# A change to a kernel

A Trainium2 kernel in raw Bass. Each change is traced through the code before it is run; then its result is given, and at the end why.

## The inputs

From the reference program:

~~~python
kernel_name = 'mk_flamingo_gated_d4_seqx_r8_5fb62d'
~~~

The reference program's inputs, by name, type and shape:

~~~text
x: float32 [4, 256, 256]
itok_BxS_13_99985: int32 [4, 256]
ctx_2048: float32 [4, 256, 256]
mask_Bx1xSxS_fk0: float32 [4, 1, 256, 256]
g_xattn: float32 [4]
g_ffn: float32 [4]
L0_ffn_gate_w: float32 [32, 256]
L0_ffn_Wg: float32 [32, 256, 96]
L0_ffn_Wu: float32 [32, 256, 96]
L0_ffn_Wd: float32 [32, 96, 256]
L0_ffn_cWg: float32 [16, 256, 128]
L0_ffn_cWu: float32 [16, 256, 128]
L0_ffn_cWd: float32 [16, 128, 256]
L1_xattn_Wq: float32 [256, 256]
L1_xattn_bq: float32 [256]
L1_xattn_Wkv: float32 [256, 512]
L1_xattn_bkv: float32 [512]
L1_xattn_Wp: float32 [256, 256]
L1_xattn_bp: float32 [256]
L1_ffn_gate_weight: float32 [128, 256]
L1_ffn_gate_up_proj: float32 [48, 192, 256]
L1_ffn_down_proj: float32 [48, 256, 96]
L1_ffn_old_to_new: int32 [128]
L2_xattn_Wq: float32 [256, 256]
L2_xattn_Wk: float32 [256, 256]
L2_xattn_Wv: float32 [256, 256]
L2_xattn_Wo: float32 [256, 256]
L2_xattn_gate: float32 [1, 32, 1, 1]
L2_ffn_gate_w: float32 [2, 256]
L2_ffn_w_gate: float32 [2, 1024, 256]
L2_ffn_w_up: float32 [2, 1024, 256]
L2_ffn_w_down: float32 [2, 256, 1024]
L3_ffn_w_gate: float32 [256, 8]
L3_ffn_w_gate_up: float32 [8, 256, 256]
L3_ffn_w_down: float32 [8, 128, 256]
L3_ffn_w_sh_gate_up: float32 [256, 1024]
L3_ffn_w_sh_down: float32 [512, 256]
~~~

## The kernel

This version passes the check below. Parts that the changes do not touch are left out, as marked.

~~~python
from contextlib import ExitStack
import numpy as np
import concourse.bass as bass
from concourse import mybir
F32 = mybir.dt.float32
F16 = mybir.dt.float16
I16 = mybir.dt.int16
I32 = mybir.dt.int32
ALU = mybir.AluOpType
ACT = mybir.ActivationFunctionType
AX = mybir.AxisListType
RMAX = bass.bass_isa.ReduceOp.max
P = 128
D = 256
KT = D // P
B, S = 4, 256
T = B * S
NT = T // P
HALF = 512
# ... lines 20 to 50 left out
HPG = 4
L2_HEADS, L2_DIM = 16, 16
L2_GROUPS = L2_HEADS // HPG
L2_UNITS = HPG * NT
L4_HEADS, L4_DIM = 32, 8
L4_GROUPS = L4_HEADS // HPG
L4_UNITS = HPG * B
AW_COLS = {"l2q": 0, "l2k": 256, "l2v": 512, "l2p": 768, "l4q": 1024, "l4k": 1280, "l4v": 1536, "l4o": 1792}
AWN = 2048
def build(nc, w_blocks, w_router, w_attn, x_in, ctxt, tok_ids, mask, g_all, l2_bias_rows, l2_bias_v,
          l4_gate, o2n_col, o2n_row, k_sel, k_rope, k_ident, k_ident16, k_tri, k_iota, out):
    ctx = ExitStack()
    with ctx:
        def sb(name, shape, dt=F32):
            return ctx.enter_context(nc.sbuf_tensor(name, shape, dt))
        def sem(name):
            return ctx.enter_context(nc.semaphore(name))
        s2_all = ctx.enter_context(nc.psum_tensor("s2_all", [P, 4, 512], F32))
        bank = [s2_all[:, i, :] for i in range(4)]
        s2 = [s2_all[:, 2 * i:2 * i + 2, :].rearrange("p a k -> p (a k)") for i in range(2)]
# ... lines 71 to 75 left out
        xt_hi = sb("xt_hi", [P, KT, T], F16)
        xt_lo = sb("xt_lo", [P, KT, T], F16)
        c_hi = sb("c_hi", [P, KT, T], F16)
        c_lo = sb("c_lo", [P, KT, T], F16)
# ... lines 80 to 87 left out
        cwt = sb("cwt", [P, T], F16)
        ffbuf = sb("ffbuf", [P, 3 * T])
        silu = ffbuf[:, 0:T].rearrange("p (s c) -> p s c", s=2)
        gated = ffbuf[:, T:2 * T].rearrange("p (s c) -> p s c", s=2)
        hid = ffbuf[:, 2 * T:3 * T].rearrange("p (s c) -> p s c", s=2)
        hid_hi = sb("hid_hi", [P, 2, HALF], F16)
        hid_lo = sb("hid_lo", [P, 2, HALF], F16)
        ident = sb("ident", [P, P])
        ident16 = sb("ident16", [P, P], F16)
        zeros16 = sb("zeros16", [P, HALF], F16)
# ... lines 98 to 112 left out
        small = sb("small", [P, 8, P])
        region = sb("region", [P, 6 * NT * D])
        R = NT * D
        ctxf = region[:, 0:R].rearrange("p (k t) -> p k t", k=KT)
        awf = region[:, R:3 * R].rearrange("p (k n) -> p k n", k=KT)
        rwf = region[:, 3 * R:3 * R + KT * ROUTER_COLS].rearrange("p (k n) -> p k n", k=KT)
        LGW = P + 8
        logits = region[:, 0:NT * LGW].rearrange("p (t e) -> p t e", t=NT)
        replaced = region[:, NT * LGW:2 * NT * LGW].rearrange("p (t e) -> p t e", t=NT)
        expo = region[:, 2 * NT * LGW:2 * NT * LGW + NT * P].rearrange("p (t e) -> p t e", t=NT)
        o = 2 * NT * LGW + NT * P
        old3 = region[:, o:o + NT * 3 * P // 2].bitcast(F16).rearrange("p (a t e) -> p a t e", a=3, t=NT)
        o += NT * 3 * P // 2
        old3t = region[:, o:o + 3 * T // 2].bitcast(F16).rearrange("p (a t) -> p a t", a=3)
        o += 3 * T // 2
        picks = region[:, o:o + NT * KEPT // 2].bitcast(F16).rearrange("p (t e) -> p t e", t=NT)
        o += NT * KEPT // 2
        keep = region[:, o:o + P]
        drop = region[:, o + P:o + 2 * P]
        o2n_r = region[:, o + 2 * P:o + 3 * P].bitcast(I32)
        o2n_c = region[:, o + 3 * P:o + 3 * P + 1].bitcast(I32)
        o2n_f = region[:, o + 3 * P + 1:o + 3 * P + 2]
        iota = region[:, o + 3 * P + 2:o + 3 * P + 2 + KEPT]
        o += 3 * P + 2 + KEPT
        o2n_map = region[:, o:o + KEPT // 2].bitcast(F16)
        o += KEPT // 2
        tri = region[:, o:o + P].bitcast(F16)
        o += P
        new_w = region[:, o:o + NT * KEPT].rearrange("p (t e) -> p t e", t=NT)
        q6 = region[:, 0:R]
        e6 = region[:, R:2 * R]
        ctx6 = region[:, 2 * R:3 * R]
        xq6 = region[:, 3 * R:3 * R + R // 2].bitcast(F16).rearrange("p (t d) -> p t d", t=NT)
        qn = region[:, 0:R].rearrange("p (t d) -> p t d", t=NT)
        kn = region[:, R:2 * R].rearrange("p (t d) -> p t d", t=NT)
        akn = region[:, 2 * R:3 * R].rearrange("p (t d) -> p t d", t=NT)
        tmp = region[:, 3 * R:4 * R].rearrange("p (t d) -> p t d", t=NT)
        vt = region[:, 2 * R:3 * R].rearrange("p (k t) -> p k t", k=KT)
        vint = region[:, 3 * R:3 * R + R // 2].bitcast(F16).rearrange("p (k t) -> p k t", k=KT)
        v16 = region[:, 4 * R:4 * R + R // 2].bitcast(F16).rearrange("p (t d) -> p t d", t=NT)
        vn = [region[:, (8 + n) * (R // 2):(9 + n) * (R // 2)].bitcast(F16).rearrange("p (t d) -> p t d", t=NT)
              for n in range(4)]
        on = xn
        bias_rows = sb("bias_rows", [P, 3, D])
        bias_v = sb("bias_v", [P, KT])
        rope = sb("rope", [P, 2, 2, L4_DIM])
        gate4 = sb("gate4", [P, L4_HEADS])
        ag = sb("ag", [P, 16 * T], F16)
        staging = [[ag[:, (3 * s + n) * T:(3 * s + n + 1) * T].rearrange("p (t h c) -> p t h c", t=NT, h=HPG)
                    for s in range(2)] for n in range(3)]
        turned = [[ag[:, (6 + 3 * s + n) * T:(7 + 3 * s + n) * T] for n in range(3)] for s in range(2)]
        v2_st = ag[:, 15 * T:16 * T].rearrange("p (s t c) -> p s t c", s=2, t=NT)
# ... lines 165 to 175 stand in the diff
                   for s in range(2)]
        block = ctx.enter_context(nc.Block())
        s_const = sem("s_const")
        s_map = sem("s_map")
        s_l2in = sem("s_l2in")
        s_l4in = sem("s_l4in")
        s_out = sem("s_out")
        s_setup = sem("s_setup")
        s_setup_act = sem("s_setup_act")
        s_v = sem("s_v")
        s_a = sem("s_a")
        s_gset = sem("s_gset")
        s_g = sem("s_g")
        ln_var = sem("ln_var")
        ln_std = sem("ln_std")
        ln_xn = sem("ln_xn")
        xt_ps = sem("xt_ps")
        xt_h = sem("xt_h")
        xt_l = sem("xt_l")
        w_land = [sem(f"w_land{j}") for j in range(RING)]
        w_split = sem("w_split")
        blk_done = sem("blk_done")
        s_gu = sem("s_gu")
        s_cw = sem("s_cw")
        s_silu = sem("s_silu")
        s_gated = sem("s_gated")
        s_hid = sem("s_hid")
        s_hh = sem("s_hh")
        s_hl = sem("s_hl")
        s_sel = sem("s_sel")
        s_logit = sem("s_logit")
        s_rexp_in = sem("s_rexp_in")
        s_rexp = sem("s_rexp")
        s_ws = sem("s_ws")
        s_cwt_ps = sem("s_cwt_ps")
        s_cwt = sem("s_cwt")
        m_old = sem("m_old")
        m_oldt = sem("m_oldt")
        m_oldc = sem("m_oldc")
        m_new = sem("m_new")
        m_pick = sem("m_pick")
        m_cum = sem("m_cum")
        a2_q = sem("a2_q")
        a2_k = sem("a2_k")
        a2_v = sem("a2_v")
        a2_qe = sem("a2_qe")
        a2_vt = sem("a2_vt")
        a2_vi = sem("a2_vi")
        a2_vtp = sem("a2_vtp")
# ... lines 225 to 252 left out
        def _(sp):
# ... lines 254 to 257 left out
            sp.dma_start(ident[:, :], k_ident).then_inc(s_const, 16)
# ... lines 259 to 280 left out
        def _(pool):
# ... lines 282 to 306 left out
            def attention2():
# ... lines 308 to 310 left out
                def stage(g, s, peeled):
                    c = bass.ds(g * 64, 64)
                    qv = qn[:, :, c].rearrange("p t (h d) -> p t h d", h=HPG)
                    kv = kn[:, :, c].rearrange("p t (h d) -> p t h d", h=HPG)
# ... lines 315 to 322 left out
                    nc.gpsimd.tensor_copy(scale_g[s], scales[:, :, :, bass.ds(g * HPG, HPG)])
# ... lines 324 to 329 left out
                with pool.Fori(1, L2_GROUPS // 2) as pair:
                    for s in range(2):
                        stage(pair * 2 + s, s, False)
            def attention4():
                pool.wait_ge(a4_ready, 1)
                for a_, v in enumerate((VS, 0.0, AVS, 0.0)):
                    m = nc.gpsimd.memset(v4_st[:, :, a_, :, :], v)
                m.then_inc(G[4, "free"], 1)
                pool.wait_ge(G[4, "free"], 1)
                def stage(g, s, peeled):
# ... lines 340 to 346 left out
                    for dst, src, hi, lo in st:
                        v = src[:, :, c].rearrange("p t (h d) -> p t h d", h=HPG)
# ... lines 349 to 352 left out
                    for dst, src, hi, lo in st:
                        v = src[:, :, c].rearrange("p t (h d) -> p t h d", h=HPG)
                        for o_ in lo:
                            nc.gpsimd.tensor_tensor(dst[:, :, :, o_:o_ + 8], v, dst[:, :, :, 0:8], ALU.subtract)
                    for a_, src in enumerate(vn):
                        m = nc.gpsimd.tensor_copy(
                            v4_st[:, s, a_, :, :].rearrange("p t (h c) -> p t h c", h=HPG)[:, :, :, 0:L4_DIM],
                            src[:, :, c].rearrange("p t (h d) -> p t h d", h=HPG))
# ... lines 361 to 363 left out
                with pool.Fori(1, L4_GROUPS // 2) as pair:
                    for s in range(2):
                        stage(pair * 2 + s, s, False)
            for l in range(NLAYERS):
# ... lines 368 to 373 left out
                if l == 6:
                    pool.wait_ge(f6_wmax, 1)
                    nc.gpsimd.partition_all_reduce(small[:, 1, 0:16], small[:, 0, 0:16], P, RMAX).then_inc(f6_all, 1)
        @block.tensor
        def _(pe):
            def mm3(outp, pairs, first=True, last=True):
                steps = [(a, c) for a, b, c, d in pairs] + [(a, d) for a, b, c, d in pairs] + \
                        [(b, c) for a, b, c, d in pairs]
                for n, (lhs, rhs) in enumerate(steps):
                    m = nc.tensor.matmul(outp, lhs, rhs, start=(first and n == 0),
                                         stop=(last and n == len(steps) - 1), skip_group_check=True)
                return m
            def transpose_xn(l):
                n = XT_ORDER.index(l)
                for b in range(4):
                    k, h = b // 2, b % 2
                    pe.wait_ge(ln_xn, l * NT + 4 * h + 4)
                    for j in range(4):
                        m = nc.tensor.transpose(bank[b][:, j * P:(j + 1) * P],
                                                xn[:, 4 * h + j, k * P:(k + 1) * P], ident[:, :])
# ... lines 394 to 411 left out
            def map_experts():
# ... lines 413 to 418 left out
                for i in range(NT):
                    t = slice(i * P, (i + 1) * P)
                    c = slice(i * KEPT, (i + 1) * KEPT)
# ... lines 422 to 426 left out
                for i in range(NT):
                    c = slice(i * KEPT, (i + 1) * KEPT)
# ... lines 429 to 432 left out
            def ffn(l):
                first, blocks = FFN[l]
                it0, it1 = first // RING, (first + blocks) // RING
                def gate_up(it, k, fresh):
# ... lines 437 to 441 left out
                    for a in range(2):
                        pairs = [(w_hi[:, s, (2 * a + kk) * P:(2 * a + kk + 1) * P],
                                  w_lo[:, s, (2 * a + kk) * P:(2 * a + kk + 1) * P],
                                  xt_hi[:, kk, h * HALF:(h + 1) * HALF],
                                  xt_lo[:, kk, h * HALF:(h + 1) * HALF]) for kk in range(KT)]
                        m = mm3(bank[2 * h + a][:, :], pairs)
                    m.then_inc(s_gu, 1)
                def combine(it, k):
# ... lines 450 to 453 left out
                    nc.tensor.matmul(bank[2 * h][:, :], w, cwt[:, h * HALF:(h + 1) * HALF],
                                     start=True, stop=True, skip_group_check=True).then_inc(s_cw, 1)
                def down(it, k):
                    s, h = k // 2, k % 2
                    pe.wait_ge(s_hl, it * UNITS + (k + 1))
                    for t in range(4):
                        i = 4 * h + t
                        pair = (hid_hi[:, h, t * P:(t + 1) * P], hid_lo[:, h, t * P:(t + 1) * P],
                                w_hi[:, s, 2 * D:3 * D], w_lo[:, s, 2 * D:3 * D])
                        m = mm3(bank[4 + i // 2][:, (i % 2) * D:(i % 2 + 1) * D], [pair], first=False, last=False)
                    m.then_inc(blk_done, 1)
                for b in range(4, 8):
                    nc.tensor.matmul(bank[b][:, :], zeros16[:, 0:P], zeros16[:, :], start=True, stop=True,
                                     skip_group_check=True)
# ... lines 468 to 493 left out
            def output_projection(l, name):
                parts = {2: L2_GROUPS, 4: 2 * L4_GROUPS}[l]
                pe.wait_ge(G[l, "free"], parts + 1)
                for b in range(4):
                    k, h = b // 2, b % 2
                    for j in range(4):
                        m = nc.tensor.transpose(bank[b][:, j * P:(j + 1) * P],
                                                on[:, 4 * h + j, k * P:(k + 1) * P], ident[:, :])
# ... lines 502 to 504 left out
            def attention2():
# ... lines 506 to 509 left out
                for b in range(4):
                    c, h = b // 2, b % 2
                    pairs = [(aw_hi[:, k, w0 + c * P:w0 + (c + 1) * P], aw_lo[:, k, w0 + c * P:w0 + (c + 1) * P],
                              c_hi[:, k, h * HALF:(h + 1) * HALF], c_lo[:, k, h * HALF:(h + 1) * HALF])
# ... lines 514 to 533 left out
                def scores(g, s, v):
                    r, i = 32 * (v // NT), v % NT
                    for h in range(2):
                        m = nc.tensor.matmul(bank[2 * (v % 2) + h][:, :], turned[s][0][r:r + 32, i * P:(i + 1) * P],
                                             turned[s][1][r:r + 32, h * HALF:(h + 1) * HALF], start=True, stop=True)
# ... lines 539 to 546 left out
                def values(g, s, v):
                    h, i = v // NT, v % NT
                    pe.wait_ge(*evacuated2(g, v))
                    for k in range(NT):
                        m = nc.tensor.matmul(bank[6][:, i * 64 + h * 16:i * 64 + (h + 1) * 16],
                                             p2_t[:, v % 2, k * P:(k + 1) * P], v2_st[:, s, k, h * 16:(h + 1) * 16],
                                             start=(k == 0), stop=(k == NT - 1), skip_group_check=True)
                    m.then_inc(G[2, "pv"], 1)
                def pair_of_groups(pair, first, last):
                    for s in range(2):
                        g, prev = pair * 2 + s, pair * 2 + (s - 1)
                        alone = first and s == 0
                        ends = last and s == 1
                        for v in range(L2_UNITS):
                            pe.wait_ge(G[2, "exp"], g * L2_UNITS + (v + 1))
                            if v + 2 < L2_UNITS:
                                scores(g, s, v + 2)
                            elif not ends:
                                if v + 2 == L2_UNITS:
                                    pe.wait_ge(G[2, "te"], g * 2 + 4)
                                scores(g + 1, 1 - s, v + 2 - L2_UNITS)
                            turn(g, v, alone)
                            if v == 1:
                                pe.wait_ge(G[2, "free"], g + 1)
                            if v:
                                values(g, s, v - 1)
                            elif not alone:
                                values(prev, 1 - s, L2_UNITS - 1)
                            if not ends and v in (8, 16):
                                turn_group(g + 1, 1 - s, v // 8 - 1)
                for n in range(2):
                    turn_group(0, 0, n)
                pe.wait_ge(G[2, "te"], 2)
                scores(0, 0, 0)
                scores(0, 0, 1)
                pair_of_groups(0, True, False)
                if L2_GROUPS > 4:
                    with pe.Fori(1, L2_GROUPS // 2 - 1) as pair:
                        pair_of_groups(pair, False, False)
                pair_of_groups(L2_GROUPS // 2 - 1, False, True)
                values(L2_GROUPS - 1, 1, L2_UNITS - 1)
                output_projection(2, "l2p")
            def attention4():
                project(x_tile, 0, "l4q", a4_p)
                project(x_tile, 4, "l4k", a4_p)
                pe.wait_ge(a4_ed, 1)
                project(x_tile, 0, "l4v", a4_p)
                pe.wait_ge(a4_e, 1)
                project(c_tile, 4, "l4k", a4_p)
                pe.wait_ge(a4_ed, 2)
                project(c_tile, 0, "l4v", a4_p)
                def turn_group(g, s, c, start):
                    if c == 0:
                        pe.wait_ge(G[4, "staged"], g + 1)
                    if start and c == 2:
                        pe.wait_ge(G[4, "te"], 1)
                    if not start:
                        pe.wait_ge(G[4, "te"], g * 3 + c)
                    for i in range(NT):
                        m = nc.tensor.transpose(bank16[7 - (c % 2 if start else 0)][:, i * P:(i + 1) * P],
                                                staging[c][s][:, i, :, :].rearrange("p h c -> p (h c)"),
# ... lines 608 to 644 stand in the diff
                    for s in range(2):
                        g, prev = pair * 2 + s, pair * 2 + (s - 1)
                        alone = first and s == 0
                        ends = last and s == 1
                        for u in range(L4_UNITS):
                            pe.wait_ge(G[4, "exp"], g * L4_UNITS + (u + 1))
                            if u + 2 < L4_UNITS:
                                scores(g, s, u + 2)
                            elif not ends:
                                scores(g + 1, 1 - s, u + 2 - L4_UNITS)
                            turn(g, u, alone)
                            if u == 1 and not alone:
                                pe.wait_ge(G[4, "free"], g * 2)
                            if u == 2:
                                pe.wait_ge(G[4, "free"], g * 2 + 1)
                            if u == L4_UNITS // 2 + 1 and not ends:
                                pe.wait_ge(G[4, "te"], g * 3 + 6)
                            if u:
                                values(g, s, u - 1)
                            elif not alone:
                                values(prev, 1 - s, L4_UNITS - 1)
                            if not ends and u in (2, 4, 6):
                                turn_group(g + 1, 1 - s, u // 2 - 1, False)
                for c in range(3):
                    turn_group(0, 0, c, True)
                pe.wait_ge(G[4, "te"], 3)
                scores(0, 0, 0)
                scores(0, 0, 1)
                pair_of_groups(0, True, False)
                with pe.Fori(1, L4_GROUPS // 2 - 1) as pair:
                    pair_of_groups(pair, False, False)
                pair_of_groups(L4_GROUPS // 2 - 1, False, True)
                values(L4_GROUPS - 1, 1, L4_UNITS - 1)
                output_projection(4, "l4o")
            def fp8_gemm():
                pe.wait_ge(f6_xq, 1)
                for k in range(KT):
                    for i in range(NT):
                        m = nc.tensor.transpose(bank16[k][:, i * P:(i + 1) * P], xq6[:, i, k * P:(k + 1) * P],
                                                ident16[:, :])
                m.then_inc(f6_tp, 1)
                pe.wait_ge(f6_tc, 1)
                pe.wait_ge(f6_wq, 1)
                for i in range(NT):
                    b = i // 2
                    for k in range(KT):
                        m = nc.tensor.matmul(bank[i][:, k * D:(k + 1) * D], xt_hi[:, k, i * P:(i + 1) * P],
                                             xt_lo[:, k, b * D:(b + 1) * D], start=True, stop=True,
                                             skip_group_check=True)
# ... lines 694 to 713 left out
        def _(act):
# ... lines 715 to 717 left out
            def transpose_xn(l):
                n = XT_ORDER.index(l)
                for b in range(4):
                    act.wait_ge(xt_ps, 4 * n + b + 1)
                    nc.scalar.activation(xt_hi[:, b // 2, (b % 2) * HALF:(b % 2 + 1) * HALF], bank[b][:, :],
                                         ACT.Copy, scale=XS).then_inc(xt_h, 1)
            def router(l):
# ... lines 725 to 727 left out
                nc.scalar.activation(expo[:, :, 0:ne], expo[:, :, 0:ne], ACT.Exp).then_inc(s_rexp, 1)
# ... lines 729 to 749 left out
            def output_projection(l):
                for b in range(4):
                    act.wait_ge(G[l, "ot"], b + 1)
                    k, c = b // 2, slice((b % 2) * HALF, (b % 2 + 1) * HALF)
                    nc.scalar.activation(xt_hi[:, k, c], bank[b][:, :], ACT.Identity,
                                         scale=small[:, 3, 64 + k:65 + k] if l == 2 else CS).then_inc(G[l, "oh"], 1)
            def attention2():
                for b in range(4):
                    act.wait_ge(a2_v, b + 1)
                    c, h = b // 2, b % 2
                    nc.scalar.activation(vt[:, c, h * HALF:(h + 1) * HALF], bank[b][:, :], ACT.Identity,
# ... lines 761 to 773 left out
                def pair_of_groups(pair, first, last):
                    for s in range(2):
                        g, prev = pair * 2 + s, pair * 2 + (s - 1)
                        alone = first and s == 0
                        ends = last and s == 1
                        for v in range(L2_UNITS):
# ... lines 780 to 783 left out
                            nc.scalar.activation(p2[:, v % 2, :], s2[v % 2], ACT.Exp,
                                                 bias=small[:, 1, s * L2_UNITS + v:s * L2_UNITS + v + 1],
                                                 scale=scale_g[s][:, 0, i, h:h + 1],
                                                 accum_out=small[:, 2, s * L2_UNITS + v:s * L2_UNITS + v + 1]
                                                 ).then_inc(G[2, "exp"], 1)
                            if v % 4 == 0 and v:
                                evacuate(g, v - 1)
                            elif v == 0 and not alone:
                                evacuate(prev, L2_UNITS - 1)
                            if not ends and v in (10, 18):
                                copy_group(g + 1, 1 - s, v // 8 - 1)
                for n in range(2):
                    copy_group(0, 0, n)
                pair_of_groups(0, True, False)
                if L2_GROUPS > 4:
                    with act.Fori(1, L2_GROUPS // 2 - 1) as pair:
                        pair_of_groups(pair, False, False)
                pair_of_groups(L2_GROUPS // 2 - 1, False, True)
                evacuate(L2_GROUPS - 1, L2_UNITS - 1)
                output_projection(2)
            def attention4():
                act.wait_ge(ln_xn, 4 * NT + 1)
                act.dma_start(mask_sb, mask).then_inc(a4_mask, 16)
                nc.scalar.activation(gate4[:, :], gate4[:, :], ACT.Tanh).then_inc(a4_gate, 1)
                def out(b0, dst, scale, n):
                    act.wait_ge(a4_p, n)
                    for b in range(4):
                        m = nc.scalar.activation(dst[:, 2 * b:2 * b + 2, :].rearrange("p t d -> p (t d)"),
                                                 bank[b0 + b][:, :], ACT.Copy, scale=scale)
                    m.then_inc(a4_e, 1)
                out(4, kn, XW, 2)
                out(0, vn[0], XW * VS, 3)
                out(4, akn, CW * KS, 4)
                out(0, vn[2], CW * AVS, 5)
                def copy_group(g, s, c, start):
                    act.wait_ge(G[4, "tp"], g * 3 + (c + 1))
                    nc.scalar.activation(turned[s][c], bank16[7 - (c % 2 if start else 0)][:, :],
                                         ACT.Copy).then_inc(G[4, "te"], 1)
                def evacuate(g, u, alone):
                    if not (alone and u < 2):
                        act.wait_ge(G[4, "pv"], g * L4_UNITS + (u - 1))
                    for a_ in range(2):
                        act.wait_ge(G[4, "pt"], g * (2 * L4_UNITS) + (2 * u + 1 + a_))
                        nc.scalar.activation(p4_hi[:, u % 2, a_ * HALF:(a_ + 1) * HALF], bank[4 + a_][:, :],
                                             ACT.Copy).then_inc(G[4, "ev_a"], 1)
                def pair_of_groups(pair, first, last):
                    for s in range(2):
                        g, prev = pair * 2 + s, pair * 2 + (s - 1)
                        alone = first and s == 0
                        ends = last and s == 1
                        for u in range(L4_UNITS):
                            act.wait_ge(G[4, "nb"], g * L4_UNITS + (u + 1))
# ... lines 836 to 846 stand in the diff
                            if u:
                                evacuate(g, u - 1, alone)
                            elif not alone:
                                evacuate(prev, L4_UNITS - 1, False)
                            if not ends and u in (3, 5, 7):
                                copy_group(g + 1, 1 - s, u // 2 - 1, False)
                for c in range(3):
                    copy_group(0, 0, c, True)
                pair_of_groups(0, True, False)
                with act.Fori(1, L4_GROUPS // 2 - 1) as pair:
                    pair_of_groups(pair, False, False)
                pair_of_groups(L4_GROUPS // 2 - 1, False, True)
                evacuate(L4_GROUPS - 1, L4_UNITS - 1, False)
                output_projection(4)
            def fp8_gemm():
                act.wait_ge(ln_xn, 6 * NT + 1)
                act.dma_start(ctx6.rearrange("p (k t) -> p k t", k=KT), ctxt).then_inc(f6_ctx, 16)
                act.wait_ge(f6_tp, 1)
                for k in range(KT):
                    m = nc.scalar.activation(xt_hi[:, k, :], bank16[k], ACT.Copy)
                m.then_inc(f6_tc, 1)
            act.wait_ge(s_const, 16 * LOADS)
            nc.scalar.activation(g_tanh[:, :], g_raw[:, :], ACT.Tanh).then_inc(s_setup_act, 1)
            nc.scalar.activation(c_hi[:, :, :], ctxf, ACT.Copy, scale=CS).then_inc(s_setup_act, 1)
            nc.scalar.activation(aw_hi[:, :, :], awf, ACT.Copy, scale=WS).then_inc(s_setup_act, 1)
            nc.scalar.activation(rw_hi[:, :, :], rwf, ACT.Copy, scale=WS).then_inc(s_setup_act, 1)
            for l in range(NLAYERS):
                norm(l)
                if l in FFN:
                    first, blocks = FFN[l]
                    act.dma_start(sel[:, 0:blocks * P], k_sel[:, first * P:(first + blocks) * P]).then_inc(s_sel, 16)
                if l == 3:
                    act.wait_ge(ln_xn, 3 * NT + 1)
                    act.dma_start(o2n_r, o2n_row.partition_broadcast(P)).then_inc(s_map, 16)
                    act.dma_start(o2n_c, o2n_col).then_inc(s_map, 16)
                    act.dma_start(iota, k_iota.partition_broadcast(P)).then_inc(s_map, 16)
                    act.dma_start(tri, k_tri).then_inc(s_map, 16)
                if l in XT_ORDER:
                    transpose_xn(l)
                if l in ROUTER:
                    router(l)
                if l == 3:
                    act.wait_ge(m_oldt, 1)
                    for a in range(3):
                        m = nc.scalar.activation(old3t[:, a, :], bank16[a], ACT.Copy)
                    m.then_inc(m_oldc, 1)
                if l in FFN:
                    ffn(l)
                if l == 2:
# ... lines 896 to 901 left out
        def _(dve):
# ... lines 903 to 919 left out
            def transpose_xn(l):
                n = XT_ORDER.index(l)
                for b in range(4):
                    c = slice((b % 2) * HALF, (b % 2 + 1) * HALF)
# ... lines 924 to 937 left out
            def router(l):
# ... lines 939 to 941 left out
                top8 = small[:, 0, 0:64].rearrange("p (t e) -> p t e", t=NT)
                total, inv = small[:, 1, 0:NT], small[:, 2, 0:NT]
# ... lines 944 to 989 left out
                if l == 1:
                    pair = weights[:, :, 0:32].rearrange("p t (c g) -> p t c g", g=2)
                    link(nc.vector.tensor_tensor(weights[:, :, 32:48], pair[:, :, :, 0], pair[:, :, :, 1], ALU.add))
# ... lines 993 to 995 left out
            def map_experts():
# ... lines 997 to 999 left out
                nc.vector.memset(small[:, 7, 0:1], 0.0).then_inc(m_old, 1)
# ... lines 1001 to 1038 left out
            def output_projection(l):
                for b in range(4):
                    k, c = b // 2, slice((b % 2) * HALF, (b % 2 + 1) * HALF)
                    dve.wait_ge(G[l, "oh"], b + 1)
                    nc.vector.scalar_tensor_tensor(out=xt_lo[:, k, c], in0=bank[b][:, :],
                                                   scalar=small[:, 3, 64 + k:65 + k] if l == 2 else CS,
# ... lines 1045 to 1059 left out
            def attention2():
# ... lines 1061 to 1075 left out
                sv, rv, svs = small[:, 3, 0:2], small[:, 3, 2:4], small[:, 3, 64:66]
# ... lines 1077 to 1087 left out
                for n, y in enumerate((qn, kn)):
                    heads = y.rearrange("p t (h d) -> p (t h) d", d=L2_DIM)
                    step, inv = small[:, 4 + n, :], small[:, 6, :]
# ... lines 1091 to 1100 left out
                link(nc.vector.tensor_scalar(small[:, 4, :], small[:, 4, :], 1.0 / KS, None, ALU.mult))
                nc.vector.tensor_scalar(small[:, 5, :], small[:, 4, :], -1.0, None, ALU.mult).then_inc(a2_ready, 1)
# ... lines 1103 to 1108 left out
                def maximum(g, s, v):
                    h, i, c = v // NT, v % NT, s * L2_UNITS + v
                    dve.wait_ge(G[2, "s"], g * L2_UNITS + (v + 1))
                    nc.vector.tensor_reduce(small[:, 0, c:c + 1], s2[v % 2], AX.X, ALU.max).then_inc(G[2, "chain"], 1)
                    dve.wait_ge(G[2, "chain"], g * L2_UNITS + (v + 1))
                    nc.vector.tensor_scalar(small[:, 1, c:c + 1], small[:, 0, c:c + 1], scale_g[s][:, 1, i, h:h + 1],
                                            float(np.log(255.0)), ALU.mult, ALU.add).then_inc(G[2, "nb"], 1)
                def normalise(g, s):
                    c = s * L2_UNITS
                    dve.wait_ge(G[2, "pv"], g * L2_UNITS + L2_UNITS)
                    nc.vector.reciprocal(small[:, 3, 0:L2_UNITS], small[:, 2, c:c + L2_UNITS]).then_inc(G[2, "sums"], 1)
                    dve.wait_ge(G[2, "sums"], g + 1)
                    inv = small[:, 3, 0:L2_UNITS].rearrange("p (h t) -> p t h", h=HPG)
                    nc.vector.tensor_tensor(on[:, :, bass.ds(g * 64, 64)].rearrange("p t (h d) -> p t h d", h=HPG),
                                            bank[6][:, :].rearrange("p (t h d) -> p t h d", t=NT, h=HPG),
                                            inv.unsqueeze(3).broadcast_to([P, NT, HPG, L2_DIM]), ALU.mult
                                            ).then_inc(G[2, "free"], 1)
                def pair_of_groups(pair, first, last):
                    for s in range(2):
                        g, prev = pair * 2 + s, pair * 2 + (s - 1)
# ... lines 1129 to 1141 left out
                if L2_GROUPS > 4:
                    with dve.Fori(1, L2_GROUPS // 2 - 1) as pair:
                        pair_of_groups(pair, False, False)
                pair_of_groups(L2_GROUPS // 2 - 1, False, True)
                normalise(L2_GROUPS - 1, 1)
                output_projection(2)
            def attention4():
                dve.wait_ge(a4_p, 1)
                isq = 1.0 / float(np.sqrt(L4_DIM))
                for b in range(4):
                    m = nc.vector.tensor_scalar(qn[:, 2 * b:2 * b + 2, :].rearrange("p t d -> p (t d)"), bank[b][:, :],
                                                XW * isq, None, ALU.mult)
                m.then_inc(a4_ed, 1)
                dve.wait_ge(a4_ed, 1)
                dve.wait_ge(a4_e, 1)
                def rotate(y):
                    for i in range(NT):
                        v = y[:, i, :].rearrange("p (h d) -> p h d", d=L4_DIM)
                        w = tmp[:, i, :].rearrange("p (h d) -> p h d", d=L4_DIM)
                        sin = rope[:, 1, i % 2, :].unsqueeze(1).broadcast_to([P, L4_HEADS, L4_DIM])
                        nc.vector.tensor_tensor(w[:, :, 0:4], v[:, :, 4:8], sin[:, :, 0:4], ALU.mult)
                        m = nc.vector.tensor_tensor(w[:, :, 4:8], v[:, :, 0:4], sin[:, :, 4:8], ALU.mult)
                    link(m)
                    for i in range(NT):
                        v = y[:, i, :].rearrange("p (h d) -> p h d", d=L4_DIM)
                        cos = rope[:, 0, i % 2, :].unsqueeze(1).broadcast_to([P, L4_HEADS, L4_DIM])
                        m = nc.vector.tensor_tensor(v, v, cos, ALU.mult)
                    link(m)
                    v = y.rearrange("p t (h d) -> p (t h) d", d=L4_DIM)
                    w = tmp.rearrange("p t (h d) -> p (t h) d", d=L4_DIM)
                    nc.vector.tensor_tensor(v[:, :, 0:4], v[:, :, 0:4], w[:, :, 0:4], ALU.subtract)
                    link(nc.vector.tensor_tensor(v[:, :, 4:8], v[:, :, 4:8], w[:, :, 4:8], ALU.add))
                def low(b0, hi, lo, scale, n):
                    dve.wait_ge(a4_e, n)
                    for b in range(4):
                        t = slice(2 * b, 2 * b + 2)
                        m = nc.vector.scalar_tensor_tensor(out=lo[:, t, :].rearrange("p t d -> p (t d)"),
                                                           in0=bank[b0 + b][:, :], scalar=scale,
                                                           in1=hi[:, t, :].rearrange("p t d -> p (t d)"),
                                                           op0=ALU.mult, op1=ALU.subtract)
                    return m
                low(0, vn[0], vn[1], XW * VS, 2).then_inc(a4_ed, 1)
                rotate(qn)
                rotate(kn)
                link(low(0, vn[2], vn[3], CW * AVS, 4))
                dve.wait_ge(a4_mask, 16)
                link(nc.vector.tensor_scalar(mask_sb, mask_sb, F32_MIN, None, ALU.max))
                dve.wait_ge(a4_gate, 1)
                nc.vector.memset(small[:, 7, 0:1], 0.0).then_inc(a4_ready, 1)
                def evacuate(g, u):
                    for a_ in range(2):
                        c = slice(a_ * HALF, (a_ + 1) * HALF)
                        dve.wait_ge(G[4, "ev_a"], g * (2 * L4_UNITS) + (2 * u + 1 + a_))
# ... lines 1195 to 1211 stand in the diff
                                            float(np.log(PS)), ALU.mult, ALU.add)
                    nc.vector.tensor_scalar(small[:, 1, c + 32:c + 34], small[:, 0, c + 32:c + 34], -1.0 / KS,
                                            float(np.log(PS)), ALU.mult, ALU.add).then_inc(G[4, "nb"], 1)
                def normalise(g, half):
                    def step(ins, n):
                        ins.then_inc(G[4, "sums"], 1)
                        dve.wait_ge(G[4, "sums"], g * 6 + (half * 3 + n))
                    tiles = NT // 2
                    o = bank[6 + half][:, 0:2 * tiles * HPG * VC].rearrange("p (t h c) -> p t h c", h=HPG, c=VC)
                    rs = small[:, 3, 32 * half:32 * half + 32].rearrange("p (t h) -> p t h", h=HPG)
                    t_o = tmp[:, half, :].rearrange("p (t h d) -> p t h d", h=HPG, d=L4_DIM)
                    dve.wait_ge(G[4, "pv"], g * L4_UNITS + (half + 1) * L4_UNITS // 2)
                    step(nc.vector.reciprocal(rs, o[:, :, :, L4_DIM]), 1)
                    gt = gate4[:, bass.ds(g * HPG, HPG)].unsqueeze(1).broadcast_to([P, tiles, HPG])
                    step(nc.vector.tensor_tensor(rs[:, tiles:, :], rs[:, tiles:, :], gt, ALU.mult), 2)
                    step(nc.vector.tensor_tensor(t_o, o[:, :, :, 0:L4_DIM],
                                                 rs.unsqueeze(3).broadcast_to([P, 2 * tiles, HPG, L4_DIM]), ALU.mult), 3)
                    nc.vector.tensor_tensor(on[:, half * tiles:(half + 1) * tiles, bass.ds(g * 32, 32)]
                                            .rearrange("p t (h d) -> p t h d", h=HPG),
                                            t_o[:, 0:tiles], t_o[:, tiles:], ALU.add).then_inc(G[4, "free"], 1)
                def pair_of_groups(pair, first, last):
                    for s in range(2):
                        g, prev = pair * 2 + s, pair * 2 + (s - 1)
                        alone = first and s == 0
                        ends = last and s == 1
                        for u in range(L4_UNITS):
                            if u + 1 < L4_UNITS:
                                maxima(g, s, u + 1)
                            elif not ends:
                                maxima(g + 1, 1 - s, 0)
                            if u == 1 and not alone:
                                normalise(prev, 1)
                            if u == L4_UNITS // 2 + 1:
                                normalise(g, 0)
                            if u:
                                evacuate(g, u - 1)
                            elif not alone:
                                evacuate(prev, L4_UNITS - 1)
                maxima(0, 0, 0)
                pair_of_groups(0, True, False)
                with dve.Fori(1, L4_GROUPS // 2 - 1) as pair:
                    pair_of_groups(pair, False, False)
                pair_of_groups(L4_GROUPS // 2 - 1, False, True)
                evacuate(L4_GROUPS - 1, L4_UNITS - 1)
                normalise(L4_GROUPS - 1, 1)
                output_projection(4)
            def fp8_gemm():
                q16, e16 = (v.rearrange("p (n c) -> p n c", c=P) for v in (q6, e6))
                wide = [P, 16, P]
                xmax, wmax, wall = small[:, 2, 0:16], small[:, 0, 0:16], small[:, 1, 0:16]
                inv, prod = small[:, 3, 0:16], small[:, 3, 64:96]
                def fp8(src, safe, dst):
                    link(nc.vector.reciprocal(inv, safe))
                    link(nc.vector.tensor_scalar(inv, inv, FP8_MAX, None, ALU.mult))
                    link(nc.vector.tensor_tensor(q16, src, inv.unsqueeze(2).broadcast_to(wide), ALU.mult))
# ... lines 1267 to 1291 left out
                for k in range(KT):
                    for i in range(NT):
                        for n in range(2):
                            c = slice(n * P, (n + 1) * P)
# ... lines 1296 to 1314 left out
            nc.vector.memset(small[:, :, :], 0.0).then_inc(s_setup, 1)
# ... lines 1316 to 1334 left out
            nc.vector.memset(small[:, 7, 0:1], 0.0).then_inc(ln_var, LAYERS + 1 - NLAYERS)
# ... lines 1336 to 1349 left out
def rope_tables():
    inv = 1.0 / 10000.0 ** (np.arange(0, L4_DIM, 2, dtype=np.float32) / L4_DIM)
    fr = np.outer(np.arange(S, dtype=np.float32), inv)
# ... lines 1353 to 1355 left out
def kernel(**inputs):
# ... lines 1357 to 1373 left out
    def flat_t(w):
        return w.reshape(-1, D).T
# ... lines 1376 to 1385 left out
    w_router = by_k(np.concatenate([a["L0_ffn_gate_w"].T, a["L1_ffn_gate_weight"].T, a["L2_ffn_gate_w"].T,
# ... lines 1387 to 1390 left out
    arrays = {
# ... lines 1392 to 1395 left out
        "ctxt": by_k(c.reshape(T, D).T),
        "tok_ids": a["itok_BxS_13_99985"].reshape(NT, P).T,
        "mask": a["mask_Bx1xSxS_fk0"].reshape(B, 2, P, S).transpose(2, 0, 1, 3),
        "g_all": np.stack([a["g_xattn"], a["g_ffn"]], axis=1).reshape(LAYERS),
        "l2_bias_rows": np.stack([a["L1_xattn_bq"], bkv[:D], a["L1_xattn_bp"]]).reshape(3 * D),
        "l2_bias_v": bkv[D:].reshape(2, P).T,
# ... lines 1402 to 1421 left out
    return np.ascontiguousarray(got.transpose(1, 0, 2)).reshape(B, S, D)
~~~

## The check

Each version is built for the chip and then run in the instruction-level simulator with its race detector on. The run must end, and the outputs must be finite and agree with the reference within bounds. A version can fail by a data race, a semaphore race, a deadlock, NaN or inf, wrong values, a read of memory that it has not written, or a refusal by the build. The simulator fills memory that was never written with NaN and refuses most reads of bytes that still belong to an earlier tile.

## Change 1, to the kernel above

~~~diff
--- before.py
+++ after.py
@@ -165,11 +165,11 @@
         p2 = ag[:, 12 * T:14 * T].bitcast(I16).rearrange("p (s k) -> p s k", s=2)
         p2_f = ag[:, 12 * T:14 * T].rearrange("p (s k) -> p s k", s=2)
         p2_t = xt_hi
-        p4 = ag[:, 12 * T:16 * T].bitcast(F32).rearrange("p (s a q k) -> p s a q k", s=2, a=2, q=2)
+        p4 = ag[:, 12 * T:16 * T].bitcast(F32).rearrange("p (s a h k) -> p s a h k", s=2, a=2, h=2)
         VC = L4_DIM + 1
         v4_st = sb("v4_st", [P, 2, 4, NT, HPG * VC], F16)
         mask_sb = ffbuf[:, 0:2 * T].rearrange("p (b q k) -> p b q k", b=B, q=2)
-        masked = ffbuf[:, 2 * T:3 * T].rearrange("p (s q k) -> p s q k", s=2, q=2)
+        masked = ffbuf[:, 2 * T:3 * T].rearrange("p (s h k) -> p s h k", s=2, h=2)
         p4_hi, p4_lo = xt_hi, xt_lo
         scales = small[:, 4:6, :].rearrange("p a (t h) -> p a t h", t=NT)
         scale_g = [small[:, 6, s * 64:(s + 1) * 64].rearrange("p (a t h) -> p a t h", a=2, t=NT)
@@ -608,37 +608,39 @@
                                                 ident16[:, :])
                     m.then_inc(G[4, "tp"], 1)
                 def scores(g, s, u):
-                    b, h = u // HPG, u % HPG
-                    r = 32 * h
+                    i, pair = u // 2, u % 2
+                    b = i // 2
                     q_t, k_t, ak_t = turned[s]
-                    for a_, kk in enumerate((k_t, ak_t)):
-                        for q in range(2):
-                            m = nc.tensor.matmul(bank[2 * (u % 2) + a_][:, q * S:(q + 1) * S],
-                                                 q_t[r:r + 32, (2 * b + q) * P:(2 * b + q + 1) * P],
-                                                 kk[r:r + 32, b * S:(b + 1) * S], start=True, stop=True,
-                                                 skip_group_check=True)
+                    for a_, h in ((0, 0), (1, 1), (0, 1), (1, 0)):
+                        r = 32 * (2 * pair + h)
+                        m = nc.tensor.matmul(bank[2 * (u % 2) + a_][:, h * S:(h + 1) * S],
+                                             q_t[r:r + 32, i * P:(i + 1) * P],
+                                             (k_t, ak_t)[a_][r:r + 32, b * S:(b + 1) * S], start=True, stop=True,
+                                             skip_group_check=True)
                     m.then_inc(G[4, "s"], 1)
                 def turn(g, u, alone):
                     for a_ in range(2):
                         if not (alone and u == 0):
                             pe.wait_ge(G[4, "ev_v"], g * (2 * L4_UNITS) + (2 * u - 1 + a_))
                         for k in range(2):
-                            for q in range(2):
-                                m = nc.tensor.transpose(bank[4 + a_][:, k * S + q * P:k * S + (q + 1) * P],
-                                                        p4[:, u % 2, a_, q, k * P:(k + 1) * P], ident[:, :])
+                            for h in range(2):
+                                m = nc.tensor.transpose(bank[4 + a_][:, k * S + h * P:k * S + (h + 1) * P],
+                                                        p4[:, u % 2, a_, h, k * P:(k + 1) * P], ident[:, :])
                         m.then_inc(G[4, "pt"], 1)
                 def values(g, s, u):
-                    b, h = u // HPG, u % HPG
+                    i, pair = u // 2, u % 2
+                    b = i // 2
                     pe.wait_ge(G[4, "ev_v"], g * (2 * L4_UNITS) + (2 * u + 2))
                     for a_ in range(2):
-                        for q in range(2):
-                            c = ((2 * a_ + b % 2) * 2 + q) * HPG * VC + h * VC
+                        for h in range(2):
+                            head = 2 * pair + h
+                            v = slice(head * VC, (head + 1) * VC)
+                            c = ((NT // 2 * a_ + i % (NT // 2)) * HPG + head) * VC
                             pairs = []
                             for k in range(2):
-                                w = a_ * HALF + k * S + q * P
+                                w = a_ * HALF + k * S + h * P
                                 pairs.append((p4_hi[:, u % 2, w:w + P], p4_lo[:, u % 2, w:w + P],
-                                              v4_st[:, s, 2 * a_, 2 * b + k, h * VC:(h + 1) * VC],
-                                              v4_st[:, s, 2 * a_ + 1, 2 * b + k, h * VC:(h + 1) * VC]))
+                                              v4_st[:, s, 2 * a_, 2 * b + k, v], v4_st[:, s, 2 * a_ + 1, 2 * b + k, v]))
                             m = mm3(bank[6 + b // 2][:, c:c + VC], pairs)
                     m.then_inc(G[4, "pv"], 1)
                 def pair_of_groups(pair, first, last):
@@ -836,11 +838,11 @@
                             if not (alone and u < 2):
                                 act.wait_ge(G[4, "pt"], g * (2 * L4_UNITS) + (2 * u - 2))
                             for a_ in range(2):
-                                for q in range(2):
-                                    c = s * 64 + a_ * 32 + 2 * u + q
-                                    src = (masked[:, u % 2, q, :] if a_ == 0
-                                           else bank[2 * (u % 2) + 1][:, q * S:(q + 1) * S])
-                                    m = nc.scalar.activation(p4[:, u % 2, a_, q, :], src, ACT.Exp,
+                                for h in range(2):
+                                    c = s * 64 + a_ * 32 + 2 * u + h
+                                    src = (masked[:, u % 2, h, :] if a_ == 0
+                                           else bank[2 * (u % 2) + 1][:, h * S:(h + 1) * S])
+                                    m = nc.scalar.activation(p4[:, u % 2, a_, h, :], src, ACT.Exp,
                                                              bias=small[:, 1, c:c + 1],
                                                              scale=1.0 if a_ == 0 else 1.0 / KS)
                             m.then_inc(G[4, "exp"], 1)
@@ -1195,17 +1197,17 @@
                         nc.vector.tensor_tensor(p4_lo[:, u % 2, c], bank[4 + a_][:, :], p4_hi[:, u % 2, c],
                                                 ALU.subtract).then_inc(G[4, "ev_v"], 1)
                 def maxima(g, s, u):
-                    b, c = u // HPG, s * 64 + 2 * u
+                    b, q, c = u // 4, u // 2 % 2, s * 64 + 2 * u
                     dve.wait_ge(G[4, "s"], g * L4_UNITS + (u + 1))
                     nc.vector.tensor_reduce(small[:, 0, c + 32:c + 34],
-                                            bank[2 * (u % 2) + 1][:, :].rearrange("p (q k) -> p q k", q=2),
+                                            bank[2 * (u % 2) + 1][:, :].rearrange("p (h k) -> p h k", h=2),
                                             AX.X, ALU.max)
-                    for q in range(2):
-                        m = nc.vector.tensor_tensor_reduce(out=masked[:, u % 2, q, :],
-                                                           in0=bank[2 * (u % 2)][:, q * S:(q + 1) * S],
+                    for h in range(2):
+                        m = nc.vector.tensor_tensor_reduce(out=masked[:, u % 2, h, :],
+                                                           in0=bank[2 * (u % 2)][:, h * S:(h + 1) * S],
                                                            in1=mask_sb[:, b, q, :], scale=1.0, scalar=F32_MIN,
                                                            op0=ALU.add, op1=ALU.max,
-                                                           accum_out=small[:, 0, c + q:c + q + 1])
+                                                           accum_out=small[:, 0, c + h:c + h + 1])
                     m.then_inc(G[4, "chain"], 1)
                     dve.wait_ge(G[4, "chain"], g * L4_UNITS + (u + 1))
                     nc.vector.tensor_scalar(small[:, 1, c:c + 2], small[:, 0, c:c + 2], -1.0,
~~~

### Trace

1. The hunks in order.
 - Views: `p4` and `masked` rename the axis `q` to `h`. Sizes and bytes are unchanged.
 - PE `scores`: a unit becomes one query tile `i` and two heads, on banks 2*(u%2)+a_ and rows r of `turned[s]`.
 - PE `turn`: the index of `p4` and banks 4 and 5 is renamed.
 - PE `values`: new `i`, `pair`, `head`, slice `v`, column `c`, banks 6 and 7, reads of `p4_hi`, `p4_lo` and `v4_st`.
 - ACT exp: the index into `small`, `masked`, `p4` and banks 2*(u%2)+1 is renamed.
 - DVE `maxima`: new `q = u // 2 % 2`. The mask is indexed by that q, and banks and accumulators by h.

2. Do all engines mean the same unit by u? L4_UNITS is 16.
 - u=0: PE has i=0, pair=0, b=0, heads 0 and 1. DVE has b=0, q=0.
 - u=7: i=3, pair=1, b=1, heads 2 and 3. DVE has 7//4=1 and 7//2%2=1, and tile 3 is batch 1, q 1.
 - u=15: i=7, pair=1, b=3. DVE has b=3, q=1.
 The sets match, and both heads share the mask `mask_sb[:, b, q, :]`, which depends on the query tile alone.

3. Do the accumulator columns agree? For s=1, u=7, DVE writes masked maxima at c+h with c=64+14=78, so columns 78 and 79. The unmasked maxima go to 110 and 111. ACT reads s*64+a_*32+2u+h, which is 78 and 79 for a_=0 and 110 and 111 for a_=1. The `nb` increment follows both scaling instructions, and ACT waits for it. Equal.

4. Is the query/key slice legal? u=7 uses `q_t[r:r+32, 384:512]` and keys 256:512 of `k_t` or `ak_t`. At u=15 the queries are 896:1024 and the keys 768:1024. r is 0 or 32 for pair 0 and 64 or 96 for pair 1, all legal row starts. The output is 128 by 256 fp32, half a bank. No access leaves its tensor.

5. Does the transposed layout still match? `turn` puts head h, key block k at k*256+h*128 of bank 4+a_. Evacuation copies all 512 columns to a_*512. `values` reads w=a_*512+k*256+h*128. At a_=1, k=1, h=1 that is 896, width 128, ending at 1024. Each head pairs with its own `v4_st[..., 2 * b + k, v]`. Values v are head*9 to head*9+9, ending at 36 for head 3. Correct.

6. Does `c` land where `normalise` reads? Layout is (t h c) with t=4*a_+i%4. For i=7, head 3, a_=1: ((4+3)*4+3)*9=279, width 9, ending at 288, which is 2*4*4*9. The old form for b=3, q=1, h=3 gave ((2+1)*2+1)*36+27=279 as well.
 Bank 6+b//2 is 6 for u=0..7 and 7 for u=8..15. `normalise(g, 0)` waits for `pv` at g*16+8, exactly the units of bank 6, so the half boundary survives. All 4 heads of tiles 0..3 are done by u=7.

7. Do the counts still hold? `s`, `exp`, `nb`, `chain` and `pv` rise once per unit, `pt` and `ev_v` twice. All `then_inc` lines stay on the last instruction of the same group. The `free` and `te` waits stand at the same trips: for g=2, u=1 the wait is free>=4, and at u=2 it is 5. Group 0's next-group scores at u=14 come after te>=6 at u=9. No deadlock shows.

8. Could the PSUM flags spoil a partial sum? In `scores` each matmul has start and stop true, so a clear of bits leaves the first half's data in place. In `values` the six steps of one `mm3` are contiguous before the next start in that bank. Both close.

9. What about the row tiles in `scores`? The old unit used one r for all four matmuls. The new loop is `for a_, h in ((0, 0), (1, 1), (0, 1), (1, 0))`. For u=0:
 - M1: bank 0, columns 0:256, rows 0:32
 - M2: bank 1, columns 256:512, rows 32:64
 - M3: bank 0, columns 256:512, rows 32:64
 - M4: bank 1, columns 0:256, rows 0:32
 M1 and M3 write one bank from different row tiles, and so do M2 and M4, over all four quadrants. For u=1 the rows are 64 and 96, banks 2 and 3. No wait stands inside the loop, and only the last matmul increments `s`.

10. Does queue order close this? The Trainium skill's PSUM page says different row tiles may not access one PSUM bank at the same time, that software must synchronise them, and that such writes were measured to raise PSUM_COLLISION at four or more fp32 columns. Here there are 256 columns. The TensorE page says matmuls of different row groups run concurrently, starting about 4 ns apart, yet start and complete in program order.

11. Does the interleaving keep M1 and M3 apart? M3 shares rows 32:64 with M2, which starts after M1, so M3 streams behind M2 and probably behind most of M1. This makes a large overlap unlikely, but it is timing. Draining output of M1 and first output of M3 have no semaphore between them. A detector that treats row tiles as separate writers finds a bank conflict at the first unit. One that takes TensorE as a single ordered queue finds none.

12. Did unchanged scores ever need this allowance? Between u and u+2 on one bank, PE waits for `exp` of u, which follows ACT and DVE reads of the banks. Changes of r across units were therefore always synchronised. The unsynchronised change of row tile inside a bank is new.

13. Weighing: indices, layouts, counters and lifetimes agree. The one exposed place is `scores`, met at the first `scores(0, 0, 0)` on every run: bank 0 written from rows 0:32 and then rows 32:64 with no wait. The alternating order softens it on the chip but supplies no ordering of the kind the skill asks for. The forecast is a PSUM bank conflict reported as a race, with a pass as the serious alternative.

Verdict before the run: it fails with a data race (chance of passing: 42 in 100).

### Result

The version failed with a data race.

~~~text
PsumBankConflict: PSUM bank conflict (core 0): PE WRITE(s2_all) and the earlier PE WRITE(s2_all) both use PSUM bank 0, partitions 0-31, and nothing orders them: the earlier instruction is PE instruction #7329 and engine PE is only synchronized with PE instructions through #7328. PSUM collision: two Tensor Engine matmuls from different row tiles (stationary operands at SBUF partitions 0 and 32, tiling mode 32x128) write the same PSUM bank quadrant (partitions 0-127 and 0-127) without ordering. The PE array runs different row tiles of one tiling mode concurrently; on trn2 this is NRT error 1004 (PSUM_COLLISION) at 4 or more fp32 columns per matmul and silently wrong sums at 1-2 columns.
Prior Instruction I-6259 :  PE Matmult wait:S[g4_te]>=3 out=[dt.float32@s2_all_set:[[2048, 128], [1, 256]]] in=[dt.float16@ag_set+7168:[[16384, 32], [1, 256]], dt.float16@ag_set+6144:[[16384, 32], [1, 128]]] start_tensor_calc=True stop_tensor_calc=True tile_size=(32, 128) tile_position=(0, 0) 
Current Instruction I-6261 :  PE Matmult out=[dt.float32@s2_all_set+256:[[2048, 128], [1, 256]]] in=[dt.float16@ag_set+531456:[[16384, 32], [1, 256]], dt.float16@ag_set+530432:[[16384, 32], [1, 128]]] start_tensor_calc=True stop_tensor_calc=True tile_size=(32, 128) tile_position=(32, 0) 
~~~

## Trying a fix

Step 9 of the trace found this fault: its M1 and M3 are I-6259 and I-6261, both in bank 0, at columns 0 and 256 (`s2_all_set+256`), from tile positions (0, 0) and (32, 0). Giving each head its own bank leaves one row tile per bank; the readers must follow.

~~~diff
--- before.py
+++ after.py
@@ -614,5 +614,5 @@
                     for a_, h in ((0, 0), (1, 1), (0, 1), (1, 0)):
                         r = 32 * (2 * pair + h)
-                        m = nc.tensor.matmul(bank[2 * (u % 2) + a_][:, h * S:(h + 1) * S],
+                        m = nc.tensor.matmul(bank[2 * (u % 2) + h][:, a_ * S:(a_ + 1) * S],
                                              q_t[r:r + 32, i * P:(i + 1) * P],
                                              (k_t, ak_t)[a_][r:r + 32, b * S:(b + 1) * S], start=True, stop=True,
@@ -842,5 +842,5 @@
                                     c = s * 64 + a_ * 32 + 2 * u + h
                                     src = (masked[:, u % 2, h, :] if a_ == 0
-                                           else bank[2 * (u % 2) + 1][:, h * S:(h + 1) * S])
+                                           else bank[2 * (u % 2) + h][:, S:2 * S])
                                     m = nc.scalar.activation(p4[:, u % 2, a_, h, :], src, ACT.Exp,
                                                              bias=small[:, 1, c:c + 1],
@@ -1201,9 +1201,9 @@
                     dve.wait_ge(G[4, "s"], g * L4_UNITS + (u + 1))
                     nc.vector.tensor_reduce(small[:, 0, c + 32:c + 34],
-                                            bank[2 * (u % 2) + 1][:, :].rearrange("p (h k) -> p h k", h=2),
+                                            s2_all[:, 2 * (u % 2):2 * (u % 2) + 2, S:2 * S],
                                             AX.X, ALU.max)
                     for h in range(2):
                         m = nc.vector.tensor_tensor_reduce(out=masked[:, u % 2, h, :],
-                                                           in0=bank[2 * (u % 2)][:, h * S:(h + 1) * S],
+                                                           in0=bank[2 * (u % 2) + h][:, 0:S],
                                                            in1=mask_sb[:, b, q, :], scale=1.0, scalar=F32_MIN,
                                                            op0=ALU.add, op1=ALU.max,
~~~

Since `pair` equals `u % 2`, banks 0 to 3 now take scores only from rows 0, 32, 64 and 96. ACT and DVE read the same head and half that PE writes, and all counts stay. ACT now reads both banks of a unit, but after `nb`, and PE rewrites them after `exp`. The risks are the two-bank strided view in the reduction and a last matmul whose increment must also cover the other row tile. Chance of passing: 88 in 100.

The patched version passed the check.

The pass confirms that one bank per head removes the conflict, and that the strided two-bank reduction and the single increment of `s` on the last matmul hold; the patched version was not run on a chip. The patch cures the fault without adding a wait. The unit of one query tile and two heads stays, and so does the freedom of the two row tiles to overlap. The three hunks were tested only together. No other printed place needs mending.

## Why change 1 failed

The rule is on the Trainium skill's PSUM page: TensorE writes from different row tiles of one tiling mode into one bank quadrant need synchronisation; here the columns are disjoint, and the message reports the pair all the same. Before the change one `r = 32 * h` served all four matmuls of a unit, and the `exp` wait stood between units on the same bank.

The chip is exposed too: the skill reports error 1004 measured for such writes at four or more columns. How far this particular pair overlaps in time was not run.

The trace in hindsight. The forecast of a data race was right, at 42 in 100 for a pass. Steps 9 and 12 decided it and hold: they place the unsynchronised change of row tile inside a unit.

The result settles step 11's open doubt: the checker treats row tiles of one tiling mode that write one bank quadrant as separate writers, and PE program order does not count as ordering between those writes. Step 11's "probably behind most of M1" was a guess about timing and remains not run. Step 9 also found M2 and M4 on bank 1. In the patched version M1 and M4 share bank 0 and rows 0:32, while M2 and M3 share bank 1 and rows 32:64, since the bank index follows `h`, as the row does.

To carry over. When a change makes one group of matmuls use several row tiles, tabulate row tile against PSUM bank for each matmul; two row tiles of one tiling mode in one bank quadrant need a wait or an explicit drain between them, even at disjoint columns.
